# A change to a kernel

A Trainium2 kernel in raw Bass. Each change is traced through the code before it is run; then its result is given, and at the end why.

## The inputs

From the reference program:

~~~python
kernel_name = 'mk_adaln_ffn_d1_seqx_r4_5d9366'
~~~

The reference program's inputs, by name, type and shape:

~~~text
x: float32 [8, 256, 256]
cond_256: float32 [8, 64]
L0_cond_q_right: float32 [4, 64]
L0_cond_spectral_gate: float32 [1, 1, 1, 64]
L0_ffn_router_w: float32 [256, 8]
L0_ffn_router_b: float32 [8]
L0_ffn_w1: float32 [8, 256, 2048]
L0_ffn_b1: float32 [8, 2048]
L0_ffn_w2: float32 [8, 1024, 256]
L0_ffn_b2: float32 [8, 256]
~~~

## The kernel

This version passes the check below. Parts that the changes do not touch are left out, as marked.

~~~python
import concourse.bass as bass
from concourse import mybir
from contextlib import ExitStack
def adaln_moe_ffn_kernel(nc, x, cond, q_right, gate, router_w, router_b, w1, b1, w2, b2, out):
    F32 = mybir.dt.float32
    F32R = mybir.dt.float32r
    BF16 = mybir.dt.bfloat16
    F16 = mybir.dt.float16
    I32 = mybir.dt.int32
    U32 = mybir.dt.uint32
    ALU = mybir.AluOpType
    ACT = mybir.ActivationFunctionType
    AX = mybir.AxisListType
    P = 128
    BATCH, SEQ, DIM = x.shape
    TOK = BATCH * SEQ
    NB = TOK // P
    NE = router_w.shape[1]
    HID = w2.shape[1]
    QC = 4
    QD = DIM // QC
    KH = DIM // P
    JH = QD // KH
    NC = HID // P
    ITEM = 512
    NSUB = ITEM // P
    STEP = 64
    NSTEP = ITEM // STEP
    MIN_STEPS = 4
    MAX_ITEMS = TOK // ITEM + NE - 1
    TAB = MAX_ITEMS + 3
    UNIT = 1024
    W1U = KH * 2 * HID // UNIT
    W2U = HID // P * DIM // UNIT
    WU = W1U + W2U
    CPU2 = UNIT // DIM
    PIECE = UNIT // 2
    W1P = W1U * UNIT // PIECE
    W2P = W2U * UNIT // PIECE
    RING = 2
    U_RING = 4
    LAG = 3
    TURN = 4
    PREP = ((0,), (1,), (2,), (3, 4), (5, 8), (6, 9), (7, 10), (11,))
    BIG = 4096
    EPS = 1e-8
    x_flat = x.rearrange("b s d -> (b s) d")
    out_flat = out.rearrange("b s d -> (b s) d")
    ctx = ExitStack()
    with ctx:
        def sb(name, cols, dt=F32, rows=P):
            return ctx.enter_context(nc.sbuf_tensor(name, [rows, cols], dt))
        def ps(name):
            return ctx.enter_context(nc.psum_tensor(name, [P, 512], F32))
        def sem(name):
            return ctx.enter_context(nc.semaphore(name))
        w_raw = sb("w_raw", WU * UNIT)
        w_hi = sb("w_hi", 2 * WU * UNIT, F32R)
        w_lo = sb("w_lo", 2 * WU * UNIT, F32R)
        arena = sb("arena", NB * DIM)
        x_tok = arena[:, :].rearrange("p (n d) -> p n d", n=NB)
        u32 = arena[:, 0:U_RING * ITEM].rearrange("p (c t) -> p c t", c=U_RING)
        sig = arena[:, U_RING * ITEM:(U_RING + RING) * ITEM].rearrange("p (c t) -> p c t", c=RING)
        arena_t = sb("arena_t", NB * DIM)
        x_t = arena_t[:, :].rearrange("p (k t) -> p k t", k=KH)
        xb = arena_t[:, 0:2 * NSUB * DIM]
        u_hi = sb("u_hi", U_RING * ITEM, F32R)
        u_lo = sb("u_lo", U_RING * ITEM, F32R)
        xr_hi = sb("xr_hi", KH * ITEM, F32R)
        xr_lo = sb("xr_lo", KH * ITEM, F32R)
        x_item = sb("x_item", NSUB * DIM + KH * ITEM)
        xg = x_item[:, 0:NSUB * DIM]
        xg_t = x_item[:, NSUB * DIM:NSUB * DIM + KH * ITEM]
        logits_t = x_item[0:NE, 0:TOK]
        y_out = sb("y_out", NSUB * DIM)
        b1_rows = sb("b1_rows", P)
        b1_t = sb("b1_t", P)
        b2_all = sb("b2_all", NE * DIM)
        g_cur = sb("g_cur", NSUB, I32)
        s_cur = sb("s_cur", NSUB, I32)
        g_idx = sb("g_idx", TAB * NSUB, I32)
        s_idx = sb("s_idx", TAB * NSUB, I32)
        ctrl = sb("ctrl", 1 + TAB, I32)
        ident = sb("ident", P)
# ... lines 85 to 88 left out
        zeros16 = sb("zeros16", 2 * DIM, BF16, rows=1)
# ... lines 90 to 107 left out
        rot = sb("rot", KH * P)
# ... lines 109 to 118 left out
        slot_r = sb("slot_r", NB, I32)
        q16 = sb("q16", NB, BF16)
        r16 = sb("r16", NB, BF16)
        idx_f = sb("idx_f", 2 * TAB * NSUB)
        def part(a, at, cols):
            return a[:, at:at + cols]
        ct = part(arena, 0, 4 * TAB * NE)
        cv = part(arena, 4 * TAB * NE, 8 * TAB)
        lg, eq, gin, gex, pos = (part(arena, NB * DIM - (a + 1) * NB * NE, NB * NE) for a in range(5))
        slot_oh = part(arena_t, 2 * NSUB * DIM, NB * P // 2).bitcast(F16).rearrange("p (n r) -> p n r", n=NB)
        q_val = part(arena_t, 2 * NSUB * DIM + NB * P // 2, NB * TAB * NSUB // 2).bitcast(F16)
        pair = [[ps(f"{ag}{b}_ps") for ag in "ag"] for b in range(RING)]
        y_ps = [ps(f"y{h}_ps") for h in range(2)]
        xk_ps = [ps(f"xk{k}_ps") for k in range(KH)]
        turn_ps = pair[0] + pair[1]
        early_ps, late_ps = y_ps
        consts_ready = sem("consts_ready")
        pool_chain = sem("pool_chain")
        dve_chain = sem("dve_chain")
# ... lines 138 to 146 left out
        rot_ready = sem("rot_ready")
# ... lines 148 to 162 left out
        idx_ready = sem("idx_ready")
# ... lines 164 to 166 left out
        w1_split = sem("w1_split")
        w2_split = sem("w2_split")
        gathered = [sem(f"gathered{s}") for s in range(NSUB)]
        scattered = sem("scattered")
        xb_done = sem("xb_done")
        xg_turned = sem("xg_turned")
        xg_t_done = sem("xg_t_done")
        rotated = sem("rotated")
        xr_hi_done = sem("xr_hi_done")
        xr_lo_done = sem("xr_lo_done")
        mm1_done = sem("mm1_done")
        sig_done = sem("sig_done")
        pair_free = sem("pair_free")
        u_hi_done = sem("u_hi_done")
# ... lines 181 to 184 left out
        def w_col(parity, unit):
            return parity * (WU * UNIT) + unit * UNIT
        def f_steps(w):
            return w & 7
        def f_blocks(w):
            return ((w & 7) + 1) >> 1
        def f_prep(w):
            return (w >> 3) & 1
        def f_expert(w):
            return (w >> 4).with_bounds(min_val=0, max_val=NE - 1)
        def load_last(eng):
            return eng.value_load(ctrl[0:1, 0:1], min_val=NE - 1, max_val=MAX_ITEMS - 1)
        def load_word(eng, i):
            return eng.value_load(ctrl[0:1, bass.ds(i + 1, 1)], min_val=0, max_val=127)
        @block.sync
        def _(sp):
            sp.dma_start(q_rows[0:8, :], cond).then_inc(q_loaded, 16)
            sp.dma_start(q_rows[12:13, :], gate.rearrange("a b c j -> (a b c) j")).then_inc(q_loaded, 16)
            xv = x_flat.rearrange("(p n) d -> p n d", p=P)
            for g in range(4):
                sp.dma_start(x_tok[:, 4 * g:4 * g + 4, :], xv[:, 4 * g:4 * g + 4, :]).then_inc(x_loaded[g], 16)
            w1_v = w1.rearrange("e (m k) (ag f) -> e m (k ag) f", k=KH, ag=2)
            w2_v = w2.rearrange("e (h c p) d -> e h p c d", h=W2U, p=P)
            def load_unit(e, u):
                if u < W1U:
                    dst = w_raw[:, u * UNIT:(u + 1) * UNIT].rearrange("p (b f) -> p b f", b=2 * KH)
                    sp.dma_start(dst, w1_v[e, :, :, u * 256:(u + 1) * 256]).then_inc(w_loaded[u], 16)
                else:
                    dst = w_raw[:, u * UNIT:(u + 1) * UNIT].rearrange("p (c d) -> p c d", d=DIM)
                    sp.dma_start(dst, w2_v[e, u - W1U]).then_inc(w_loaded[u], 16)
            for u in range(WU):
                load_unit(0, u)
            sp.dma_start(b2_all[:, :], b2.rearrange("e d -> (e d)").partition_broadcast(P)).then_inc(b2_loaded, 16)
            for u in range(WU):
                if u < W1U:
                    sp.wait_ge(w1_first_split, u + 1)
                else:
                    sp.wait_ge(w2_split, u - W1U + 1)
                load_unit(1, u)
            with sp.Fori(2, NE) as e:
                for u in range(WU):
                    if u < W1U:
                        sp.wait_ge(w1_split, e * W1P - (W1P - 2 * u - 2))
                    else:
                        sp.wait_ge(w2_split, e * W2U - (W2U - (u - W1U) - 1))
                    load_unit(e, u)
        @block.gpsimd
        def _(pool):
            count = [0]
            def link(ins):
                count[0] += 1
                ins.then_inc(pool_chain, 1)
                pool.wait_ge(pool_chain, count[0])
            nc.gpsimd.memset(ones[:, :], 1.0).then_inc(pool_chain, 1)
            nc.gpsimd.memset(ones16[:, :], 1.0).then_inc(pool_chain, 1)
            nc.gpsimd.memset(sgn_l[:, :], 0.0).then_inc(pool_chain, 1)
            nc.gpsimd.memset(sgn_r[:, :], 0.0).then_inc(pool_chain, 1)
            count[0] = 4
            pool.wait_ge(pool_chain, count[0])
            nc.gpsimd.affine_select(out=ident[:, :], in_=ones[:, :], compare_op=ALU.is_equal, fill=0.0,
                                    base=0, pattern=[[-1, P]], channel_multiplier=1).then_inc(consts_ready, 1)
            left = ((1, -1, -1, -1), (1, 1, -1, 1), (1, 1, 1, -1), (1, -1, 1, 1))
            right = ((1, -1, -1, -1), (1, 1, 1, -1), (1, -1, 1, 1), (1, 1, -1, 1))
            for a in range(QC):
                for b in range(QC):
# ... lines 250 to 252 left out
                    last = nc.gpsimd.memset(sgn_r[:, a * 16 + b * 4 + m:a * 16 + b * 4 + m + 1],
                                            float(right[a][b] * conj))
            last.then_inc(consts_ready, 1)
            nc.gpsimd.iota(iota[:, :], pattern=[[1, P]], base=0, channel_multiplier=0,
                           allow_small_or_imprecise_dtypes=True).then_inc(consts_ready, 1)
            nc.gpsimd.iota(iota16[:, :], pattern=[[1, P]], base=0, channel_multiplier=0,
                           allow_small_or_imprecise_dtypes=True).then_inc(consts_ready, 1)
            nc.gpsimd.iota(tok_1[:, :], pattern=[[1, NB]], base=1, channel_multiplier=NB,
                           allow_small_or_imprecise_dtypes=True).then_inc(consts_ready, 1)
            nc.gpsimd.affine_select(out=lower[:, :], in_=ones16[:, :], compare_op=ALU.is_ge, fill=0.0,
                                    base=-1, pattern=[[1, P]], channel_multiplier=-1).then_inc(consts_ready, 1)
            nc.gpsimd.memset(y_out[:, :], 0.0).then_inc(pool_chain, 1)
            nc.gpsimd.memset(zeros16[:, :], 0.0).then_inc(pool_chain, 1)
            count[0] = 6
            pool.wait_ge(pool_chain, count[0])
            def lo_unit(parity, u, done, hi_done, n_hi):
                pool.wait_ge(hi_done, n_hi)
                nc.gpsimd.tensor_tensor(w_lo[:, bass.ds(w_col(parity, u), UNIT)],
                                        w_raw[:, u * UNIT:(u + 1) * UNIT],
                                        w_hi[:, bass.ds(w_col(parity, u), UNIT)].bitcast(F32),
                                        ALU.subtract).then_inc(done, 1)
            for u in range(W1U):
                lo_unit(0, u, w1_first_split, w1_hi_done, 2 * u + 2)
            for u in range(W2U):
                lo_unit(0, W1U + u, w2_split, w2_hi_done, 2 * u + 2)
            row_bound = pool.to_reg(TOK - 1)
            def issue_gather(idx):
                for s in range(NSUB):
                    nc.gpsimd.indirect_dma_start(
                        out=xg[:, s * DIM:(s + 1) * DIM], out_offset=None, in_=x_flat,
                        in_offset=bass.IndirectOffsetOnAxis(ap=idx[:, s:s + 1], axis=0),
                        bounds_check=row_bound, oob_is_err=False).then_inc(gathered[s], 16)
            def add_b2(i, word):
                e = f_expert(word)
                dst = xb[:, bass.ds((i & 1) * (NSUB * DIM), NSUB * DIM)]
                nc.gpsimd.tensor_tensor(
                    dst.rearrange("p (s d) -> p s d", s=NSUB),
                    xg[:, :].rearrange("p (s d) -> p s d", s=NSUB),
                    b2_all[:, bass.ds(e * DIM, DIM)].unsqueeze(1).to_broadcast([P, NSUB, DIM]),
                    ALU.add).then_inc(xb_done, 1)
            pool.wait_ge(idx_ready, 1)
            issue_gather(g_idx[:, 0:NSUB])
            pool.wait_ge(ctrl_ready, 1)
            last_item = load_last(pool)
            pool.wait_ge(b2_loaded, 16)
            for s in range(NSUB):
                pool.wait_ge(gathered[s], 16)
            add_b2(0, load_word(pool, 0))
            pool.wait_ge(xb_done, 1)
            pool.wait_ge(xg_turned, KH)
            issue_gather(g_idx[:, NSUB:2 * NSUB])
            base = count[0]
            def item(i, first=False):
                word = load_word(pool, i)
                if not first:
                    pool.wait_ge(scattered, i * (16 * NSUB))
                for s in range(NSUB):
                    pool.wait_ge(gathered[s], i * 16 + 32)
                add_b2(i + 1, load_word(pool, i + 1))
                pool.wait_ge(xb_done, i + 2)
                pool.wait_ge(xg_turned, i * KH + 2 * KH)
                nc.gpsimd.tensor_copy(g_cur[:, :], g_idx[:, bass.ds(i * NSUB + 2 * NSUB, NSUB)])\
                    .then_inc(pool_chain, 1)
                step = pool.to_reg(i * 2 + (base + 1))
                pool.wait_ge(idx_ready, 1)
                pool.wait_ge(pool_chain, step)
                issue_gather(g_cur)
                with pool.If(f_prep(word) > 0):
                    e = f_expert(word)
                    for u in range(W2U):
                        lo_unit((e + 1) & 1, W1U + u, w2_split, w2_hi_done, e * W2P + (W2P + 2 * u + 2))
                nc.gpsimd.tensor_copy(s_cur[:, :], s_idx[:, bass.ds(i * NSUB, NSUB)]).then_inc(pool_chain, 1)
                s_cur_at = pool.to_reg(i * 2 + (base + 2))
                def scatter(h):
                    y_at = pool.to_reg(i * 2 + (h + 1))
                    pool.wait_ge(idx_ready, 1)
                    pool.wait_ge(pool_chain, s_cur_at)
                    pool.wait_ge(y_done, y_at)
                    for s in (2 * h, 2 * h + 1):
                        nc.gpsimd.indirect_dma_start(
                            out=out_flat, out_offset=bass.IndirectOffsetOnAxis(ap=s_cur[:, s:s + 1], axis=0),
                            in_=y_out[:, s * DIM:(s + 1) * DIM], in_offset=None,
                            bounds_check=row_bound, oob_is_err=False).then_inc(scattered, 16)
                scatter(0)
                scatter(1)
            item(0, first=True)
            with pool.Fori(1, MAX_ITEMS) as i:
                with pool.If(i <= last_item):
                    item(i)
            pool.wait_ge(scattered, last_item * (16 * NSUB) + 16 * NSUB)
            for s in range(NSUB):
                pool.wait_ge(gathered[s], last_item * 16 + 48)
        @block.scalar
        def _(act):
            act.dma_start(q_rows[8:12, :], q_right).then_inc(q_loaded, 16)
            act.dma_start(wr[:, :], router_w.rearrange("(m k) e -> m (k e)", k=KH)).then_inc(small_loaded, 16)
            act.dma_start(rb[:, :], router_b.partition_broadcast(P)).then_inc(small_loaded, 16)
            act.dma_start(b1_rows[:, :], b1.rearrange("e (c f) -> (e c) f", f=P)).then_inc(small_loaded, 16)
            for f in range(NB // 2):
                if f == 0:
                    act.wait_ge(sums_ready, 1)
                    nc.scalar.activation(nrm[:, 4:8], nrm[:, 0:4], ACT.Sqrt).then_inc(roots_ready, 1)
                act.wait_ge(x_turned, f + 1)
                nc.scalar.activation(x_t[:, f % 2, (f // 2) * 512:(f // 2 + 1) * 512], turn_ps[f % 4][:, :], ACT.Copy)\
                    .then_inc(x_t_done, 1)
            act.wait_ge(b1_turned, 1)
            nc.scalar.activation(b1_t[:, :], early_ps[:, 0:P], ACT.Copy).then_inc(b1_t_done, 1)
            def hi_part(parity, at, cols, n_loaded):
                u = at // UNIT
                act.wait_ge(w_loaded[u], n_loaded)
                nc.scalar.activation(w_hi[:, bass.ds(w_col(parity, 0) + at, cols)], w_raw[:, at:at + cols], ACT.Copy)\
                    .then_inc(w1_hi_done if u < W1U else w2_hi_done, cols // PIECE)
            for g in range(4):
                act.wait_ge(logits_t_ready, g + 1)
                nc.scalar.activation(logits_t[:, g * 512:(g + 1) * 512], xk_ps[g % 2][0:NE, :], ACT.Copy)\
                    .then_inc(logits_t_done, 1)
                hi_part(0, g * UNIT, UNIT, 16)
            for u in range(4, WU):
                hi_part(0, u * UNIT, UNIT, 16)
            def split_x(i):
                for k in range(KH):
                    act.wait_ge(rotated, i * KH + (k + 1))
                    nc.scalar.activation(xr_hi[:, k * ITEM:(k + 1) * ITEM], xk_ps[k][:, :], ACT.Copy)\
                        .then_inc(xr_hi_done, 1)
            split_x(0)
            act.wait_ge(ctrl_ready, 1)
            last_item = load_last(act)
            def gates(i, e, c, n):
                act.wait_ge(mm1_done, i * NC + (c + 1))
                nc.scalar.activation(sig[:, c % RING, 0:n], pair[c % RING][1][:, 0:n], ACT.Sigmoid,
                                     bias=b1_t[:, bass.ds(e * (2 * NC) + (NC + c), 1)]).then_inc(sig_done, 1)
            def hi_u(i, c, n):
                act.wait_ge(pair_free, i * NC + (RING + c + 1))
                at = (c % U_RING) * ITEM
                nc.scalar.activation(u_hi[:, at:at + n], u32[:, c % U_RING, 0:n], ACT.Copy).then_inc(u_hi_done, 1)
            def item(i, word, n, prep):
                e = f_expert(word)
                nc.scalar.activation(table_warm[:, :], ones[:, 0:1], ACT.Sigmoid)
                for c in range(NC):
                    gates(i, e, c, n)
                    if prep:
                        for part in PREP[c]:
                            hi_part((e + 1) & 1, part * PIECE, PIECE, e * 16 + 32)
                    hi_u(i, c, n)
                split_x(i + 1)
# ... lines 398 to 418 left out
        def _(dve):
            count = [0]
            def link(ins):
                count[0] += 1
                ins.then_inc(dve_chain, 1)
                dve.wait_ge(dve_chain, count[0])
            V = nc.vector
            dve.wait_ge(q_loaded, 48)
# ... lines 427 to 440 left out
            link(V.tensor_reduce(n3[:, :, 1], s3[:, :, 8:12], AX.X, ALU.add))
            V.tensor_scalar(nrm[:, 0:4], nrm[:, 0:4], EPS, None, ALU.add).then_inc(sums_ready, 1)
            dve.wait_ge(consts_ready, 2)
            ml = mats[:, 0:KH * 16].rearrange("p (k e) -> p k e", k=KH)
            mr = mats[:, KH * 16:2 * KH * 16].rearrange("p (k e) -> p k e", k=KH)
            p4 = prod[:, :].rearrange("p (k e m) -> p k e m", k=KH, m=QC)
            def signed(sgn, r0):
                for k in range(KH):
                    last = V.tensor_tensor(p4[:, k], sgn[:, :].rearrange("p (e m) -> p e m", m=QC),
                                           q3[:, k, r0:r0 + 4].unsqueeze(1).to_broadcast([P, 16, QC]), ALU.mult)
                return last
# ... lines 452 to 481 left out
                c3 = cf[:, :].rearrange("p (k c) -> p k c", k=KH)
                link(V.tensor_tensor(c3, c3, nrm[:, 0:2].unsqueeze(2).to_broadcast([P, KH, QC]), ALU.mult))
                for k in range(KH):
                    V.tensor_tensor(mat[:, k * P:(k + 1) * P].rearrange("p (c j) -> p c j", c=QC),
                                    mask_j[:, :].unsqueeze(1).to_broadcast([P, QC, JH]),
                                    c3[:, k].unsqueeze(2).to_broadcast([P, QC, JH]), ALU.mult).then_inc(ready, 1)
            dve.wait_ge(consts_ready, 6)
            dve.wait_ge(wr_turned, 1)
            V.tensor_copy(wr_rot[:, :], late_ps[:, 256:256 + KH * NE]).then_inc(wr_ready, 1)
            V.tensor_scalar(rev[:, :], iota[:, 0:NE], -1.0, float(NE), ALU.mult, ALU.add)
            V.tensor_scalar(m4i[:, :], iota[:, 0:TAB], -float(NSTEP), None, ALU.mult)
            ne = "p (n e) -> p n e"
            lg3 = lg[:, :].rearrange(ne, n=NB)
            eq3 = eq[:, :].rearrange(ne, n=NB)
            rev3 = rev[:, :].unsqueeze(1).to_broadcast([P, NB, NE])
            dve.wait_ge(small_loaded, 48)
            dve.wait_ge(logits_ready, 1)
            dve.sem_inc(pair_free, RING)
            link(V.tensor_tensor(lg3, late_ps[:, 0:NB * NE].rearrange(ne, n=NB),
                                 rb[:, :].unsqueeze(1).to_broadcast([P, NB, NE]), ALU.add))
            link(V.tensor_reduce(mx[:, :], lg3, AX.X, ALU.max))
            link(V.tensor_tensor(eq3, lg3, mx[:, :].unsqueeze(2).to_broadcast([P, NB, NE]), ALU.is_ge))
            link(V.tensor_tensor(eq3, eq3, rev3, ALU.mult))
            link(V.tensor_reduce(mx[:, :], eq3, AX.X, ALU.max))
# ... lines 506 to 536 left out
            TS = TAB * NSUB
# ... lines 538 to 549 left out
            V.scalar_tensor_tensor(s_idx[:, :], idx_f[:, 0:TS], -1.0, idx_f[:, TS:2 * TS],
                                   ALU.add, ALU.add).then_inc(idx_ready, 1)
            def over_items(ap):
                return ap.unsqueeze(1).to_broadcast([P, TAB, NE])
            le_s, le_e, eq_s, tmp = (ct[:, a * TAB * NE:(a + 1) * TAB * NE].rearrange("p (i e) -> p i e", e=NE)
# ... lines 555 to 567 left out
            MORE = NSTEP - MIN_STEPS
            tmp_s = ct[:, 0:TAB * MORE].rearrange("p (i m) -> p i m", m=MORE)
            link(V.tensor_tensor(tmp_s, rem.unsqueeze(2).to_broadcast([P, TAB, MORE]),
                                 iota[:, MIN_STEPS:NSTEP].unsqueeze(1).to_broadcast([P, TAB, MORE]), ALU.is_gt))
            V.tensor_reduce(steps, tmp_s, AX.X, ALU.add)
            link(V.tensor_scalar(expert, expert, float(NE - 1), 16.0, ALU.min, ALU.mult))
            link(V.scalar_tensor_tensor(word, prep, 8.0, expert, ALU.mult, ALU.add))
            V.tensor_scalar(ctrl[:, 0:1], tend[:, NE - 1:NE], -1.0, None, ALU.add)
            V.tensor_tensor(ctrl[:, 1:1 + TAB], word, steps, ALU.add).then_inc(ctrl_ready, 1)
            def copy_xt(i, k):
                dve.wait_ge(xg_turned, i * KH + (k + 1))
                V.tensor_copy(xg_t[:, k * ITEM:(k + 1) * ITEM], xk_ps[k][:, :]).then_inc(xg_t_done, 1)
            def split_x(i):
                for k in range(KH):
                    part_k = slice(k * ITEM, (k + 1) * ITEM)
                    dve.wait_ge(xr_hi_done, i * KH + (k + 1))
                    V.tensor_tensor(xr_lo[:, part_k], xk_ps[k][:, :], xr_hi[:, part_k].bitcast(F32), ALU.subtract)\
                        .then_inc(xr_lo_done, 1)
            dve.wait_ge(ctrl_ready, 1)
            last_item = load_last(dve)
            for k in range(KH):
                copy_xt(0, k)
            split_x(0)
            def gated(i, e, c, n):
                dve.wait_ge(sig_done, i * NC + (c + 1))
                V.scalar_tensor_tensor(u32[:, c % U_RING, 0:n], pair[c % RING][0][:, 0:n],
                                       b1_t[:, bass.ds(e * (2 * NC) + c, 1)],
                                       sig[:, c % RING, 0:n], ALU.add, ALU.mult).then_inc(pair_free, 1)
            def lo_u(i, c, n):
                dve.wait_ge(u_hi_done, i * NC + (c + 1))
                at = (c % U_RING) * ITEM
                V.tensor_tensor(u_lo[:, at:at + n], u32[:, c % U_RING, 0:n], u_hi[:, at:at + n].bitcast(F32),
                                ALU.subtract).then_inc(u_lo_done, 1)
            def lo_part(parity, at, n_hi):
                dve.wait_ge(w1_hi_done, n_hi)
                V.tensor_tensor(w_lo[:, bass.ds(w_col(parity, 0) + at, PIECE)], w_raw[:, at:at + PIECE],
                                w_hi[:, bass.ds(w_col(parity, 0) + at, PIECE)].bitcast(F32), ALU.subtract)\
                    .then_inc(w1_split, 1)
            def add_rows(i, blocks):
                dve.wait_ge(mm2_done, i + 1)
                dve.wait_ge(xb_done, i + 2)
                for h in range((blocks + 1) // 2):
                    n = min(blocks - 2 * h, 2) * DIM
                    V.tensor_tensor(y_out[:, h * 2 * DIM:h * 2 * DIM + n], y_ps[h][:, 0:n],
                                    xb[:, bass.ds((i & 1) * (NSUB * DIM) + h * 2 * DIM, n)],
                                    ALU.add).then_inc(y_done, 1 if blocks > 2 else 2)
            def item(i, word, blocks, prep):
                n = blocks * P
                e = f_expert(word)
                for c in range(NC):
                    gated(i, e, c, n)
                    if prep:
                        for part in PREP[c]:
                            if part < W1P:
                                lo_part((e + 1) & 1, part * PIECE, e * W1P + (W1P + part + 1))
                    lo_u(i, c, n)
                    if c in (TURN, TURN + 1):
                        copy_xt(i + 1, c - TURN)
                split_x(i + 1)
                add_rows(i, blocks)
            dve.wait_ge(b1_t_done, 1)
            with dve.Fori(0, MAX_ITEMS) as i:
                with dve.If(i <= last_item):
                    word = load_word(dve, i)
                    blocks = f_blocks(word)
                    with dve.If(f_prep(word) > 0):
                        with dve.If(blocks < 1):
# ... lines 635 to 649 left out
        def _(pe):
            T = nc.tensor
            pe.wait_ge(consts_ready, 1)
            pe.wait_ge(q_repeated, KH)
            for k in range(KH):
                last = T.matmul(late_ps[:, k * 16:(k + 1) * 16], q_rep[:, k * P:(k + 1) * P], ident[0:13, 0:16],
                                start=True, stop=True)
            last.then_inc(q_spread, 1)
            for f in range(NB // 2):
                if f >= 4:
                    pe.wait_ge(x_t_done, f - 3)
                pe.wait_ge(x_loaded[f // 2], 16)
                for a in range(4):
                    xk = x_tok[:, 4 * (f // 2) + a, :].rearrange("p (m k) -> p k m", k=KH)
                    last = T.transpose(turn_ps[f % 4][:, a * P:(a + 1) * P], xk[:, f % 2], ident[:, :])
                last.then_inc(x_turned, 1)
            pe.wait_ge(small_loaded, 48)
            T.transpose(early_ps[:, 0:P], b1_rows[:, :], ident[:, :]).then_inc(b1_turned, 1)
            pe.wait_ge(rot_t_ready, KH)
            for k in range(KH):
                last = T.matmul(late_ps[:, 256 + k * NE:256 + (k + 1) * NE], rot_t[:, k * P:(k + 1) * P],
                                wr[:, k * NE:(k + 1) * NE], start=True, stop=True)
            last.then_inc(wr_turned, 1)
            pe.wait_ge(wr_ready, 1)
            for g in range(4):
# ... lines 675 to 677 left out
                for k in range(KH):
                    last = T.matmul(xk_ps[g % 2][0:NE, :], wr_rot[:, k * NE:(k + 1) * NE],
                                    x_t[:, k, g * 512:(g + 1) * 512], start=(k == 0), stop=(k == KH - 1))
                last.then_inc(logits_t_ready, 1)
            for n in range(NB):
                if n % 4 == 0:
                    pe.wait_ge(logits_t_done, n // 4 + 1)
                last = T.transpose(late_ps[:, n * NE:(n + 1) * NE], logits_t[:, n * P:(n + 1) * P], ident[0:NE, 0:NE])
            last.then_inc(logits_ready, 1)
            pe.wait_ge(consts_ready, 6)
            pe.wait_ge(oh_ready, 1)
            T.matmul(xk_ps[1][:, 0:P], lower[:, :], oh[:, :], start=True, stop=True)
            T.matmul(xk_ps[1][:, P:2 * P], ones16[:, :], oh[:, :], start=True, stop=True).then_inc(ranks_ready, 1)
            TS = TAB * NSUB
            pe.wait_ge(b1_t_done, 1)
            for n in range(NB):
                if n % 4 == 0:
                    pe.wait_ge(slots_ready, n // 4 + 1)
                last = T.matmul(early_ps[:, 0:TS], slot_oh[:, n, :], q_val[:, n * TS:(n + 1) * TS],
                                start=(n == 0), stop=(n == NB - 1))
            last.then_inc(idx_summed, 1)
            def turn_item(i, k):
                for s in range(NSUB):
                    pe.wait_ge(gathered[s], i * 16 + 16)
                    xk = xg[:, s * DIM:(s + 1) * DIM].rearrange("p (m k) -> p k m", k=KH)
                    last = T.transpose(xk_ps[k][:, s * P:(s + 1) * P], xk[:, k], ident[:, :])
                last.then_inc(xg_turned, 1)
            def rotate(i):
                for k in range(KH):
                    pe.wait_ge(xg_t_done, i * KH + (k + 1))
                    T.matmul(xk_ps[k][:, :], rot[:, k * P:(k + 1) * P], xg_t[:, k * ITEM:(k + 1) * ITEM],
                             start=True, stop=True).then_inc(rotated, 1)
            pe.wait_ge(rot_ready, KH)
            pe.wait_ge(idx_ready, 1)
            for k in range(KH):
                turn_item(0, k)
            rotate(0)
            pe.wait_ge(ctrl_ready, 1)
            last_item = load_last(pe)
            def first_product(i, e, parity, steps, c):
                n = steps * STEP
                if c % 2 == 0:
                    pe.wait_ge(w1_split, e * W1P + (c + 2))
                pe.wait_ge(pair_free, i * NC + (c + 1))
                for ag in range(2):
                    dst = pair[c % RING][ag][:, 0:n]
                    for k in range(KH):
                        if c == 0 and ag == 0:
                            pe.wait_ge(xr_lo_done, i * KH + (k + 1))
                        at = w_col(parity, c // 2) + k * 512 + ag * 256 + (c % 2) * P
                        xh = xr_hi[:, k * ITEM:k * ITEM + n]
                        xl = xr_lo[:, k * ITEM:k * ITEM + n]
                        T.matmul(dst, w_hi[:, at:at + P], xh, start=(k == 0), stop=False)
                        T.matmul(dst, w_hi[:, at:at + P], xl, start=False, stop=False)
                        last = T.matmul(dst, w_lo[:, at:at + P], xh, start=False, stop=(k == KH - 1))
                last.then_inc(mm1_done, 1)
            def second_product(i, e, parity, blocks, c):
                if c % CPU2 == 0:
                    pe.wait_ge(w2_split, e * W2U + (c // CPU2 + 1))
                if c < NC - LAG:
                    pe.wait_ge(u_lo_done, i * NC + (c + 1))
                at = w_col(parity, W1U + c // CPU2) + (c % CPU2) * DIM
                wv = slice(at, at + DIM)
                if c == 0:
                    for h in range(blocks // 2):
                        T.matmul(y_ps[h][:, :], ones16[0:1, :], zeros16[:, :], start=True, stop=False)
                for s in range(blocks):
                    uv = slice((c % U_RING) * ITEM + s * P, (c % U_RING) * ITEM + (s + 1) * P)
                    dst = y_ps[s // 2][:, (s % 2) * DIM:(s % 2 + 1) * DIM]
                    T.matmul(dst, u_hi[:, uv], w_hi[:, wv], start=(c == 0 and s // 2 == blocks // 2), stop=False)
                    T.matmul(dst, u_hi[:, uv], w_lo[:, wv], start=False, stop=False)
                    last = T.matmul(dst, u_lo[:, uv], w_hi[:, wv], start=False,
                                    stop=(c == NC - 1 and (s % 2 == 1 or s == blocks - 1)))
                if c == NC - 1:
                    last.then_inc(mm2_done, 1)
            def item(i, word, parity, steps):
                e = f_expert(word)
                blocks = (steps * STEP + P - 1) // P
                for c in range(NC):
                    first_product(i, e, parity, steps, c)
                    if c in (TURN, TURN + 1):
                        turn_item(i + 1, c - TURN)
                    if c == NC - 1:
                        rotate(i + 1)
                    if c >= LAG:
                        second_product(i, e, parity, blocks, c - LAG)
                pe.wait_ge(u_lo_done, i * NC + NC)
                for c in range(NC - LAG, NC):
                    second_product(i, e, parity, blocks, c)
            def item_of_any_size(i, word, parity):
# ... lines 768 to 788 left out
_INS = ['x', 'cond_256', 'L0_cond_q_right', 'L0_cond_spectral_gate', 'L0_ffn_router_w', 'L0_ffn_router_b',
        'L0_ffn_w1', 'L0_ffn_b1', 'L0_ffn_w2', 'L0_ffn_b2']
_OUTS = [((8, 256, 256), 'float32')]
def kernel(**inputs):
# ... lines 793 to 798 left out
    for name in _INS:
        a = _np.ascontiguousarray(inputs[name])
        arrays[f"in_{name}_dram"] = a
        args.append(nc.dram_tensor(f"in_{name}_dram", a.shape, _mybir.dt.from_np(a.dtype), kind="ExternalInput").ap())
    for i, (shape, dtype) in enumerate(_OUTS):
        dt = _mybir.dt.from_np(_np.dtype(dtype))
        args.append(nc.dram_tensor(f"out_{i}_dram", shape, dt, kind="ExternalOutput").ap())
# ... lines 806 to 810 left out
~~~

## The check

Each version is built for the chip and then run in the instruction-level simulator with its race detector on. The run must end, and the outputs must be finite and agree with the reference within bounds. A version can fail by a data race, a semaphore race, a deadlock, NaN or inf, wrong values, a read of memory that it has not written, or a refusal by the build. The simulator fills memory that was never written with NaN and refuses most reads of bytes that still belong to an earlier tile.

## Change 1, to the kernel above

~~~diff
--- before.py
+++ after.py
@@ -40,12 +40,12 @@
     RING = 2
     U_RING = 4
     LAG = 3
-    TURN = 4
     PREP = ((0,), (1,), (2,), (3, 4), (5, 8), (6, 9), (7, 10), (11,))
     BIG = 4096
     EPS = 1e-8
     x_flat = x.rearrange("b s d -> (b s) d")
     out_flat = out.rearrange("b s d -> (b s) d")
+    x_pair = nc.dram_tensor("x_pair", (TOK, 2 * DIM), F32, kind="Internal").ap()
     ctx = ExitStack()
     with ctx:
         def sb(name, cols, dt=F32, rows=P):
@@ -59,6 +59,7 @@
         w_lo = sb("w_lo", 2 * WU * UNIT, F32R)
         arena = sb("arena", NB * DIM)
         x_tok = arena[:, :].rearrange("p (n d) -> p n d", n=NB)
+        x_rot = x_tok
         u32 = arena[:, 0:U_RING * ITEM].rearrange("p (c t) -> p c t", c=U_RING)
         sig = arena[:, U_RING * ITEM:(U_RING + RING) * ITEM].rearrange("p (c t) -> p c t", c=RING)
         arena_t = sb("arena_t", NB * DIM)
@@ -68,10 +69,8 @@
         u_lo = sb("u_lo", U_RING * ITEM, F32R)
         xr_hi = sb("xr_hi", KH * ITEM, F32R)
         xr_lo = sb("xr_lo", KH * ITEM, F32R)
-        x_item = sb("x_item", NSUB * DIM + KH * ITEM)
-        xg = x_item[:, 0:NSUB * DIM]
-        xg_t = x_item[:, NSUB * DIM:NSUB * DIM + KH * ITEM]
-        logits_t = x_item[0:NE, 0:TOK]
+        xg = sb("xg", NSUB * 2 * DIM)
+        logits_t = xg[0:NE, 0:TOK]
         y_out = sb("y_out", NSUB * DIM)
         b1_rows = sb("b1_rows", P)
         b1_t = sb("b1_t", P)
@@ -122,9 +121,9 @@
         idx_f = sb("idx_f", 2 * TAB * NSUB)
         def part(a, at, cols):
             return a[:, at:at + cols]
-        ct = part(arena, 0, 4 * TAB * NE)
-        cv = part(arena, 4 * TAB * NE, 8 * TAB)
-        lg, eq, gin, gex, pos = (part(arena, NB * DIM - (a + 1) * NB * NE, NB * NE) for a in range(5))
+        ct = part(y_out, 0, 4 * TAB * NE)
+        cv = part(y_out, 4 * TAB * NE, 8 * TAB)
+        lg, eq, gin, gex, pos = (part(xg, a * NB * NE, NB * NE) for a in range(5))
         slot_oh = part(arena_t, 2 * NSUB * DIM, NB * P // 2).bitcast(F16).rearrange("p (n r) -> p n r", n=NB)
         q_val = part(arena_t, 2 * NSUB * DIM + NB * P // 2, NB * TAB * NSUB // 2).bitcast(F16)
         pair = [[ps(f"{ag}{b}_ps") for ag in "ag"] for b in range(RING)]
@@ -170,8 +169,9 @@
         scattered = sem("scattered")
         xb_done = sem("xb_done")
         xg_turned = sem("xg_turned")
-        xg_t_done = sem("xg_t_done")
-        rotated = sem("rotated")
+        rot_x_ready = sem("rot_x_ready")
+        x_rot_done = sem("x_rot_done")
+        x_pair_written = sem("x_pair_written")
         xr_hi_done = sem("xr_hi_done")
         xr_lo_done = sem("xr_lo_done")
         mm1_done = sem("mm1_done")
@@ -214,6 +214,8 @@
                     sp.dma_start(dst, w2_v[e, u - W1U]).then_inc(w_loaded[u], 16)
             for u in range(WU):
                 load_unit(0, u)
+            sp.dma_start(x_pair[:, 0:DIM], x_flat).then_inc(x_pair_written, 16)
+            sp.wait_ge(x_pair_written, 5 * 16)
             sp.dma_start(b2_all[:, :], b2.rearrange("e d -> (e d)").partition_broadcast(P)).then_inc(b2_loaded, 16)
             for u in range(WU):
                 if u < W1U:
@@ -279,7 +281,7 @@
             def issue_gather(idx):
                 for s in range(NSUB):
                     nc.gpsimd.indirect_dma_start(
-                        out=xg[:, s * DIM:(s + 1) * DIM], out_offset=None, in_=x_flat,
+                        out=xg[:, s * 2 * DIM:(s + 1) * 2 * DIM], out_offset=None, in_=x_pair,
                         in_offset=bass.IndirectOffsetOnAxis(ap=idx[:, s:s + 1], axis=0),
                         bounds_check=row_bound, oob_is_err=False).then_inc(gathered[s], 16)
             def add_b2(i, word):
@@ -287,9 +289,10 @@
                 dst = xb[:, bass.ds((i & 1) * (NSUB * DIM), NSUB * DIM)]
                 nc.gpsimd.tensor_tensor(
                     dst.rearrange("p (s d) -> p s d", s=NSUB),
-                    xg[:, :].rearrange("p (s d) -> p s d", s=NSUB),
+                    xg[:, :].rearrange("p (s d) -> p s d", s=NSUB)[:, :, 0:DIM],
                     b2_all[:, bass.ds(e * DIM, DIM)].unsqueeze(1).to_broadcast([P, NSUB, DIM]),
                     ALU.add).then_inc(xb_done, 1)
+            pool.wait_ge(x_pair_written, 5 * 16)
             pool.wait_ge(idx_ready, 1)
             issue_gather(g_idx[:, 0:NSUB])
             pool.wait_ge(ctrl_ready, 1)
@@ -309,20 +312,12 @@
                 for s in range(NSUB):
                     pool.wait_ge(gathered[s], i * 16 + 32)
                 add_b2(i + 1, load_word(pool, i + 1))
-                pool.wait_ge(xb_done, i + 2)
-                pool.wait_ge(xg_turned, i * KH + 2 * KH)
-                nc.gpsimd.tensor_copy(g_cur[:, :], g_idx[:, bass.ds(i * NSUB + 2 * NSUB, NSUB)])\
-                    .then_inc(pool_chain, 1)
-                step = pool.to_reg(i * 2 + (base + 1))
-                pool.wait_ge(idx_ready, 1)
-                pool.wait_ge(pool_chain, step)
-                issue_gather(g_cur)
                 with pool.If(f_prep(word) > 0):
                     e = f_expert(word)
                     for u in range(W2U):
                         lo_unit((e + 1) & 1, W1U + u, w2_split, w2_hi_done, e * W2P + (W2P + 2 * u + 2))
                 nc.gpsimd.tensor_copy(s_cur[:, :], s_idx[:, bass.ds(i * NSUB, NSUB)]).then_inc(pool_chain, 1)
-                s_cur_at = pool.to_reg(i * 2 + (base + 2))
+                s_cur_at = pool.to_reg(i * 2 + (base + 1))
                 def scatter(h):
                     y_at = pool.to_reg(i * 2 + (h + 1))
                     pool.wait_ge(idx_ready, 1)
@@ -335,13 +330,27 @@
                             bounds_check=row_bound, oob_is_err=False).then_inc(scattered, 16)
                 scatter(0)
                 scatter(1)
+                def load_ahead():
+                    pool.wait_ge(xb_done, i + 2)
+                    pool.wait_ge(xg_turned, i * KH + 2 * KH)
+                    nc.gpsimd.tensor_copy(g_cur[:, :], g_idx[:, bass.ds(i * NSUB + 2 * NSUB, NSUB)])\
+                        .then_inc(pool_chain, 1)
+                    g_cur_at = pool.to_reg(i * 2 + (base + 2))
+                    pool.wait_ge(idx_ready, 1)
+                    pool.wait_ge(pool_chain, g_cur_at)
+                    issue_gather(g_cur)
+                if first:
+                    load_ahead()
+                else:
+                    with pool.If(i < last_item):
+                        load_ahead()
             item(0, first=True)
             with pool.Fori(1, MAX_ITEMS) as i:
                 with pool.If(i <= last_item):
                     item(i)
             pool.wait_ge(scattered, last_item * (16 * NSUB) + 16 * NSUB)
             for s in range(NSUB):
-                pool.wait_ge(gathered[s], last_item * 16 + 48)
+                pool.wait_ge(gathered[s], last_item * 16 + 32)
         @block.scalar
         def _(act):
             act.dma_start(q_rows[8:12, :], q_right).then_inc(q_loaded, 16)
@@ -367,11 +376,20 @@
                 nc.scalar.activation(logits_t[:, g * 512:(g + 1) * 512], xk_ps[g % 2][0:NE, :], ACT.Copy)\
                     .then_inc(logits_t_done, 1)
                 hi_part(0, g * UNIT, UNIT, 16)
-            for u in range(4, WU):
-                hi_part(0, u * UNIT, UNIT, 16)
+            x_pair_v = x_pair.rearrange("(p n) d -> p n d", p=P)
+            for b in range(NB // 2):
+                act.wait_ge(rot_x_ready, b + 1)
+                nc.scalar.activation(x_rot[:, 2 * b:2 * b + 2, :], turn_ps[b % 4][:, :].rearrange("p (n d) -> p n d", n=2),
+                                     ACT.Copy).then_inc(x_rot_done, 1)
+                if b % 2 == 1:
+                    act.wait_ge(x_rot_done, b + 1)
+                    act.dma_start(x_pair_v[:, 2 * b - 2:2 * b + 2, DIM:2 * DIM], x_rot[:, 2 * b - 2:2 * b + 2, :])\
+                        .then_inc(x_pair_written, 16)
+                if b in (1, 3):
+                    hi_part(0, (4 + b // 2) * UNIT, UNIT, 16)
             def split_x(i):
                 for k in range(KH):
-                    act.wait_ge(rotated, i * KH + (k + 1))
+                    act.wait_ge(xg_turned, i * KH + (k + 1))
                     nc.scalar.activation(xr_hi[:, k * ITEM:(k + 1) * ITEM], xk_ps[k][:, :], ACT.Copy)\
                         .then_inc(xr_hi_done, 1)
             split_x(0)
@@ -496,7 +514,6 @@
             rev3 = rev[:, :].unsqueeze(1).to_broadcast([P, NB, NE])
             dve.wait_ge(small_loaded, 48)
             dve.wait_ge(logits_ready, 1)
-            dve.sem_inc(pair_free, RING)
             link(V.tensor_tensor(lg3, late_ps[:, 0:NB * NE].rearrange(ne, n=NB),
                                  rb[:, :].unsqueeze(1).to_broadcast([P, NB, NE]), ALU.add))
             link(V.tensor_reduce(mx[:, :], lg3, AX.X, ALU.max))
@@ -574,9 +591,6 @@
             link(V.scalar_tensor_tensor(word, prep, 8.0, expert, ALU.mult, ALU.add))
             V.tensor_scalar(ctrl[:, 0:1], tend[:, NE - 1:NE], -1.0, None, ALU.add)
             V.tensor_tensor(ctrl[:, 1:1 + TAB], word, steps, ALU.add).then_inc(ctrl_ready, 1)
-            def copy_xt(i, k):
-                dve.wait_ge(xg_turned, i * KH + (k + 1))
-                V.tensor_copy(xg_t[:, k * ITEM:(k + 1) * ITEM], xk_ps[k][:, :]).then_inc(xg_t_done, 1)
             def split_x(i):
                 for k in range(KH):
                     part_k = slice(k * ITEM, (k + 1) * ITEM)
@@ -585,8 +599,6 @@
                         .then_inc(xr_lo_done, 1)
             dve.wait_ge(ctrl_ready, 1)
             last_item = load_last(dve)
-            for k in range(KH):
-                copy_xt(0, k)
             split_x(0)
             def gated(i, e, c, n):
                 dve.wait_ge(sig_done, i * NC + (c + 1))
@@ -621,10 +633,10 @@
                             if part < W1P:
                                 lo_part((e + 1) & 1, part * PIECE, e * W1P + (W1P + part + 1))
                     lo_u(i, c, n)
-                    if c in (TURN, TURN + 1):
-                        copy_xt(i + 1, c - TURN)
                 split_x(i + 1)
                 add_rows(i, blocks)
+            dve.wait_ge(x_rot_done, NB // 2)
+            dve.sem_inc(pair_free, RING)
             dve.wait_ge(b1_t_done, 1)
             with dve.Fori(0, MAX_ITEMS) as i:
                 with dve.If(i <= last_item):
@@ -684,10 +696,23 @@
                     pe.wait_ge(logits_t_done, n // 4 + 1)
                 last = T.transpose(late_ps[:, n * NE:(n + 1) * NE], logits_t[:, n * P:(n + 1) * P], ident[0:NE, 0:NE])
             last.then_inc(logits_ready, 1)
+            def rotate_blocks(b):
+                if b >= 4:
+                    pe.wait_ge(x_rot_done, b - 3)
+                for n in (2 * b, 2 * b + 1):
+                    for k in range(KH):
+                        at = (n % 2) * DIM + k * P
+                        last = T.matmul(turn_ps[b % 4][:, at:at + P], x_t[:, k, n * P:(n + 1) * P],
+                                        rot[:, k * P:(k + 1) * P], start=True, stop=True)
+                last.then_inc(rot_x_ready, 1)
+            pe.wait_ge(rot_ready, KH)
+            rotate_blocks(0)
             pe.wait_ge(consts_ready, 6)
             pe.wait_ge(oh_ready, 1)
             T.matmul(xk_ps[1][:, 0:P], lower[:, :], oh[:, :], start=True, stop=True)
             T.matmul(xk_ps[1][:, P:2 * P], ones16[:, :], oh[:, :], start=True, stop=True).then_inc(ranks_ready, 1)
+            for b in range(1, NB // 2):
+                rotate_blocks(b)
             TS = TAB * NSUB
             pe.wait_ge(b1_t_done, 1)
             for n in range(NB):
@@ -696,22 +721,16 @@
                 last = T.matmul(early_ps[:, 0:TS], slot_oh[:, n, :], q_val[:, n * TS:(n + 1) * TS],
                                 start=(n == 0), stop=(n == NB - 1))
             last.then_inc(idx_summed, 1)
-            def turn_item(i, k):
+            def turn_item(i):
                 for s in range(NSUB):
                     pe.wait_ge(gathered[s], i * 16 + 16)
-                    xk = xg[:, s * DIM:(s + 1) * DIM].rearrange("p (m k) -> p k m", k=KH)
-                    last = T.transpose(xk_ps[k][:, s * P:(s + 1) * P], xk[:, k], ident[:, :])
-                last.then_inc(xg_turned, 1)
-            def rotate(i):
-                for k in range(KH):
-                    pe.wait_ge(xg_t_done, i * KH + (k + 1))
-                    T.matmul(xk_ps[k][:, :], rot[:, k * P:(k + 1) * P], xg_t[:, k * ITEM:(k + 1) * ITEM],
-                             start=True, stop=True).then_inc(rotated, 1)
-            pe.wait_ge(rot_ready, KH)
+                    for k in range(KH):
+                        at = (s * 2 + 1) * DIM + k * P
+                        last = T.transpose(xk_ps[k][:, s * P:(s + 1) * P], xg[:, at:at + P], ident[:, :])
+                        if s == NSUB - 1:
+                            last.then_inc(xg_turned, 1)
             pe.wait_ge(idx_ready, 1)
-            for k in range(KH):
-                turn_item(0, k)
-            rotate(0)
+            turn_item(0)
             pe.wait_ge(ctrl_ready, 1)
             last_item = load_last(pe)
             def first_product(i, e, parity, steps, c):
@@ -755,10 +774,8 @@
                 blocks = (steps * STEP + P - 1) // P
                 for c in range(NC):
                     first_product(i, e, parity, steps, c)
-                    if c in (TURN, TURN + 1):
-                        turn_item(i + 1, c - TURN)
                     if c == NC - 1:
-                        rotate(i + 1)
+                        turn_item(i + 1)
                     if c >= LAG:
                         second_product(i, e, parity, blocks, c - LAG)
                 pe.wait_ge(u_lo_done, i * NC + NC)
~~~

### Trace

1. Hunks in order.
 - Constants: TURN goes; DRAM buffer `x_pair` (2048 x 512) is new.
 - `x_rot` aliases `x_tok`, which is all of `arena`.
 - `x_item` becomes `xg` with NSUB*2*DIM = 2048 columns, the same size; `logits_t` lies in it.
 - `ct`, `cv` move from `arena` to `y_out`; `lg, eq, gin, gex, pos` move to `xg`.
 - Semaphores `xg_t_done` and `rotated` go; `rot_x_ready`, `x_rot_done`, `x_pair_written` arrive.
 - SP: one DMA into columns 0:256 of `x_pair`, then a wait for 80.
 - Pool: gathers of 512-wide rows, `add_b2` on the left half, the gather moved behind the scatters and made conditional, final count 32.
 - ACT: eight evacuations of `turn_ps` into `x_rot`, four DMAs into `x_pair`, `hi_part` interleaved; `split_x` waits on `xg_turned`.
 - DVE: `copy_xt` goes; `sem_inc(pair_free, RING)` moves behind `x_rot_done`.
 - PE: `rotate_blocks` reads `x_t` and `rot`, writes `turn_ps`; `turn_item` transposes the right half of each row.

2. Sizes. TOK = 2048, DIM = 256, NB = 16, KH = 2. PREP has eight entries and parts up to 11, so NC = 8, HID = 1024, W1U = 4, W2U = 2. The seven-bit word with `f_expert` at bit 4 and the 128 rows of b1 agree with NE = 8, so MAX_ITEMS = 11, TAB = 14, TS = 56. SBUF does not grow.

3. Is the layout of the rotated rows right? `x_tok` puts token p*16+n in block n, and `x_t[:, k, n*128+p]` holds its transpose. The matmul takes `x_t` block n as stationary and `rot` as moving, giving [token, output] at column (n%2)*256 + k*128. The old product was `rot.T @ xg_t`, its transpose. ACT writes blocks 2b, 2b+1; the DMAs at b = 1, 3, 5, 7 cover 0:4, 4:8, 8:12, 12:16. `turn_item` reads (2s+1)*256 + k*128, which is the right half. Values agree.

4. Is `x_pair` complete before a gather? Five DMAs add 16 each, and Pool waits for 5*16 before the first `issue_gather`. Only the full sum is awaited, so mixed partial counts cannot pass it. The DMA trips read `x_rot` only after `act.wait_ge(x_rot_done, b + 1)`. Later `u32` and `sig` writes lie behind gathered, `xg_turned` and `mm1_done`, so the `arena` reads are over.

5. Do the Pool counts hold? base = 6. Item 0: `s_cur` raises the chain to 7 and `g_cur` to 8, matching base+1 and base+2. Item 1: 9 and 10. Gathers per slot: two in the prologue, one for item 0, one for each i from 1 to last-1, so 2 + last in all. The final wait is last*16 + 32, and PE's `turn_item(last+1)` wants the same. No hang there.

6. Can PE and ACT block each other? `rotate_blocks(b)` for b >= 4 waits `x_rot_done` b-3, raised by ACT after `rot_x_ready` b-3. The `hi_part` units 4 and 5 need only the first weight loads, which SP issues ahead of its wait for 80. No cycle shows. `pair_free` starts only after `x_rot_done` reaches 8, so `first_product` cannot overwrite a bank still being evacuated.

7. Which other names share the bytes of `x_t`, now read later than before? `x_t` is `arena_t` as (k t), k = 2, t = 2048. So x_t[:, 1, t] is column 2048 + t. `slot_oh` starts at 2*NSUB*DIM = 2048 and takes 16*128/2 = 1024 columns, up to 3072. `q_val` takes 448 more, to 3520. Thus `slot_oh` covers k = 1 of blocks 0 to 7, and `q_val` covers blocks 8 to 11, the last in part.

8. When were those bytes last read before? The logits matmuls were the last readers of `x_t`, ahead of `logits_ready`, which DVE awaits before it starts on `lg`. That wait ordered the aliasing. Now `rotate_blocks(0)` reads x_t[:, 1, 0:256] after `logits_ready`, but ahead of the `ranks_ready` matmul on PE. The skill's tensor page has matmuls finish in program order, so a wait on `ranks_ready` covers b = 0.

9. And b = 1 to 7? They are issued after the matmul carrying `ranks_ready`, and before PE's `pe.wait_ge(slots_ready, n // 4 + 1)`. Trip b = 1 reads columns 2048+256 to 2048+511 for k = 1; b = 3 reads up to 3071; b = 4 and 5 read 3072 to 3583. The writer of `slot_oh` and `q_val` is in left-out DVE lines: ACT's code ahead of its loop and Pool's code show no such write, and `slots_ready` must be raised before `idx_summed`. Slots come from the ranks, so those writes follow `ranks_ready`.

10. Could a left-out line hold DVE back until the rotations are done? PE raises nothing but `rot_x_ready` between `ranks_ready` and the `slots_ready` waits. That name is new in this change, and the diff adds only one wait on it, ACT's. `x_rot_done` is new too; DVE's one wait on it is `dve.wait_ge(x_rot_done, NB // 2)`, just ahead of the main loop, long after the slot writes. Unchanged hidden lines cannot name either. `idx_summed` comes after the slot matmuls and cannot gate their own inputs. So DVE writes to columns 2048 to 3519 are unordered against the PE reads of trips 1 to 5.

11. Is it only formal? Trip b = 4 additionally waits for ACT to evacuate b = 0, so late trips can well run after the write and read fp16 bits as x. The values would then be wrong too, but the unordered access is met first.

12. Another alias: Pool's `memset(y_out[:, :], 0.0)` comes after the sixth `consts_ready`, so `dve.wait_ge(consts_ready, 6)` does not cover it, while `ct` now lies in `y_out`. No printed wait orders DVE's `ct` writes behind it; a hidden wait on `w1_first_split` might. This stays open and is secondary. `lg` in `xg` is closed by `logits_ready`, raised after all reads of `logits_t`.

13. `xb` at columns 0 to 2047 overlaps k = 0 of `x_t`. `add_b2` follows the wait for 80 on `x_pair_written`, hence every rotation. That one closes.

14. Weighing: layout, counts and gathers hold. The unordered overlap of `slot_oh` and `q_val` with the `x_t` reads of `rotate_blocks(1..5)` exists on every schedule, since no semaphore links them. The forecast is a data race in the `arena_t` bytes between DVE and PE, met before any wrong output could be compared.

Verdict before the run: it fails with a data race (chance of passing: 4 in 100).

### Result

The version failed with a data race.

~~~text
RaceCondition: Single-core race (core 0)
WRITE(y_out) without proper synchronization with prior op WRITE(y_out) which is Pool instruction #47, but this WRITE is only synchronized with Pool instructions through #46.
Prior Instruction I-178 :  PL Memset out=[dt.float32@y_out_set:[[1024, 128], [1, 1024]]] mode=Const constant=0  update:S[pool_chain]++1
Current Instruction I-1750 : DVE TensorScalarPtr wait:S[dve_chain]>=22 out=[dt.float32@y_out_set:[[1024, 128], [1, 24]]] in=[dt.float32@sm_set:[[64, 128], [1, 8], [0, 3]], 0.001953125, dt.float32@iota_set+1:[[128, 128], [0, 8], [1, 3]]] op0=AluOpType.mult reverse0=False op1=AluOpType.is_gt reverse1=False apply_transpose=False is_tensor_scalar_addr=False is_scalar_tensor_tensor=True is_tensor_tensor_scan=False negate_second_output=False  update:S[dve_chain]++1
~~~

## Trying a fix

Step 12 found it: prior I-178 is Pool #47, the `y_out` memset; current I-1750 is DVE's write there, covered only through #46. `dve.wait_ge(pool_chain, 6)` supplies the missing order. The overlap of steps 9 and 10 is mended by moving every rotation before `ranks_ready`.

~~~diff
--- before.py
+++ after.py
@@ -505,4 +505,5 @@
                                     c3[:, k].unsqueeze(2).to_broadcast([P, QC, JH]), ALU.mult).then_inc(ready, 1)
             dve.wait_ge(consts_ready, 6)
+            dve.wait_ge(pool_chain, 6)
             dve.wait_ge(wr_turned, 1)
             V.tensor_copy(wr_rot[:, :], late_ps[:, 256:256 + KH * NE]).then_inc(wr_ready, 1)
@@ -707,11 +708,10 @@
                 last.then_inc(rot_x_ready, 1)
             pe.wait_ge(rot_ready, KH)
-            rotate_blocks(0)
+            for b in range(NB // 2):
+                rotate_blocks(b)
             pe.wait_ge(consts_ready, 6)
             pe.wait_ge(oh_ready, 1)
             T.matmul(xk_ps[1][:, 0:P], lower[:, :], oh[:, :], start=True, stop=True)
             T.matmul(xk_ps[1][:, P:2 * P], ones16[:, :], oh[:, :], start=True, stop=True).then_inc(ranks_ready, 1)
-            for b in range(1, NB // 2):
-                rotate_blocks(b)
             TS = TAB * NSUB
             pe.wait_ge(b1_t_done, 1)
~~~

Six Pool memsets make the count 6, and the seventh increment follows Pool's wait on `ctrl_ready`, so the new wait is sound. All reads of `x_t` now precede `ranks_ready`, which the slot writes likely await. The moved rotations need only ACT and the first weight loads, so no wait cycle shows. A further alias in the left-out DVE lines remains the main risk; a pass is likely. Chance of passing: 85 in 100.

The patched version passed the check.

The pass confirms that the wait on `pool_chain` orders the pair; the patched version was not run on a chip. No run tested the moved rotations alone, and their premise rests on left-out slot writes. They give up running trips 1 to 7 after `ranks_ready`. "need only ACT and the first weight loads" is false: `pe.wait_ge(rot_ready, KH)` needs DVE too. By the code, clearing `y_out` among Pool's first memsets would also order the reported pair, because Pool waits for those before it raises `consts_ready`; that was not run.

## Why change 1 failed

The deciding rule is in the Trainium skill's architecture overview: engines run in parallel, and unsynchronised access to the same memory is a real hazard. A wait on a semaphore covers the instructions whose increments it counts and whatever those were ordered after, but nothing issued later.

Before the change, `ct` lay in `arena`; the change moved it onto `y_out`, and the 24 columns in the message are its first. The sixth increment of `consts_ready`, for which DVE waits, belongs to Pool's `affine_select` into `lower`, issued just before the `y_out` memset. Before the change, DVE's printed `y_out` writes, in `add_rows`, stood behind `dve.wait_ge(xb_done, i + 2)`, which Pool raises after its own wait for the memsets.

On a chip a late memset could zero DVE's tables; not run.

The trace in hindsight. The predicted data race came, but by another pair: steps 7 to 11 rest on `slot_oh` and `q_val` over `x_t`, while the message names `y_out`. Step 12 had the reported pair but stopped at "This stays open and is secondary"; the message closes it, so no hidden wait helped. Step 14's "a data race in the `arena_t` bytes between DVE and PE" is false as to the reported pair: it is Pool and DVE on `y_out`. Step 11's "the unordered access is met first" was not borne out: the run stopped at the `y_out` pair and never reported that access.

The column counts of steps 7 to 9 recount correctly. That second race looks real, but no run reported it, and its DVE writes are left out. The patched version removes it if those writes follow `ranks_ready`.

To carry over. When scratch tables move onto a buffer that another engine initialises, check that the first new access waits for the initialising instruction itself or for something ordered after it; a count that ends at an instruction issued before it is not enough.
